# A change to a kernel

A Trainium2 kernel in raw Bass. Each change is traced through the code before it is run; then its result is given, and at the end why.

## The inputs

From the reference program:

~~~python
kernel_name = 'mk_seq_postln_d2_jaxref_r4_7f2bab'
~~~

The reference program's inputs, by name, type and shape:

~~~text
L0_attn_x: float32 [4, 1024, 256]
L0_attn_w_qkv: float32 [768, 256]
L0_attn_w_out: float32 [256, 256]
L0_ffn_W_r: float32 [256, 256]
L0_ffn_W_k: float32 [256, 256]
L0_ffn_W_v: float32 [256, 256]
L0_ffn_mu_r: float32 [256]
L0_ffn_mu_k: float32 [256]
L1_attn_Wq: float32 [256, 256]
L1_attn_bq: float32 [256]
L1_attn_Wk: float32 [256, 256]
L1_attn_bk: float32 [256]
L1_attn_Wv: float32 [256, 256]
L1_attn_bv: float32 [256]
L1_attn_Wo: float32 [256, 256]
L1_attn_bo: float32 [256]
L1_attn_random_features: float32 [16, 64]
L1_ffn_ln1_g: float32 [256]
L1_ffn_ln1_b: float32 [256]
L1_ffn_Wqkv: float32 [256, 768]
L1_ffn_Wproj: float32 [256, 256]
L1_ffn_ln2_g: float32 [256]
L1_ffn_ln2_b: float32 [256]
L1_ffn_Wgate: float32 [256, 8]
L1_ffn_W1: float32 [8, 256, 1024]
L1_ffn_b1: float32 [8, 1024]
L1_ffn_W2: float32 [8, 1024, 256]
L1_ffn_b2: float32 [8, 256]
~~~

## The kernel

This version passes the check below. Parts that the changes do not touch are left out, as marked.

~~~python
from collections import namedtuple
from contextlib import ExitStack
import numpy as np
import concourse.bass as bass
from concourse import mybir
ALU = mybir.AluOpType
ACT = mybir.ActivationFunctionType
AX = mybir.AxisListType
F32 = mybir.dt.float32
BF16 = mybir.dt.bfloat16
U32 = mybir.dt.uint32
P = 128
B, T, D = 4, 1024, 256
NT = T // P
NC = D // P
H, HD = 16, 16
HG = 4
NG = H // HG
# ... lines 19 to 25 left out
E_, F_, TOPK = 8, 1024, 2
N = B * T
CAP = 2 * N // E_
NF = F_ // P
CT = CAP // P
NEG = -2.0 ** 100
EPS = 1e-5
BANK = 512
# ... lines 34 to 36 left out
def semaphores(nc, ctx, prefix, names):
    made = {n: ctx.enter_context(nc.semaphore(f"{prefix}_{n}")) for n in names.split()}
    return named(dict(made, all=[h for n, h in made.items() if not n.endswith("_gathered")]))
# ... lines 40 to 42 left out
def clear(nc, sems):
    with nc.Block() as block:
        @block.gpsimd
        def _(pool):
            zero(pool, sems)
def dve_chain(dve, sem):
    count = [0]
    def link(ins):
        count[0] += 1
        ins.then_inc(sem, 1)
        dve.wait_ge(sem, count[0])
# ... lines 54 to 61 left out
class Script:
    RING = 4
    def __init__(self, windowed):
        def pieces(t, keys):
            if windowed:
                return [((2 * j, 2 * j + 1), 0, 0) for j in range(2)]
            first, last = (0, P * t + P) if keys else (P * t, T)
# ... lines 69 to 71 left out
        def prep(g):
            out = [("proj", g, 0)]
            for k in range(5):
                cuts = [(x, g, k) for x in ("rotate", "rot", "high", "rest", "mid", "low")] if k < 4 else []
                at = time.next_proj[min(g, 2)]
# ... lines 77 to 96 left out
        def beside(*lists):
            at = [(start + (i + 1) * (end - start) / len(x), n, i)
# ... lines 99 to 127 left out
        at = steps.index(("out", NG - 1, 0))
        steps[at:at] = [("back", 0), ("back", 1)]
        self.steps = steps
        self.order, self.bank, self.after = {}, {}, {}
        count, ring = {}, []
# ... lines 133 to 145 left out
        self.first = {}
# ... lines 147 to 152 left out
def attention(nc, u, s, over, windowed, later):
    plan = Script(windowed)
    filling = (WINDOWED if windowed else CAUSAL).scalar_repeats
    order = plan.order
# ... lines 157 to 159 left out
    def turned(x):
# ... lines 161 to 167 left out
    with nc.Block() as block:
        @block.sync
        def _(sp):
            for g in range(NG):
                sp.wait_ge(s.tr_read, order[("rows", g)] + 1)
                for j in range(3):
                    sp.dma_start(u.qk[g % 3][KS + j:KS + j + 1, 0:HG, :].rearrange("o h (t q) -> o (h t) q", q=P),
                                 u.mrow[32 * j:32 * j + 32, :]).then_inc(s.m_rows, 16)
            sp.wait_ge(s.m_rows, 48 * NG)
            sp.wait_ge(later, 16 * len(LATER_WEIGHTS))
        @block.tensor
        def _(pe):
            for x in plan.steps:
# ... lines 181 to 207 left out
                elif kind == "max":
# ... lines 209 to 220 left out
                    else:
                        h, last = heads[0], e == P * t + P
# ... lines 223 to 228 left out
                elif kind == "exp":
# ... lines 230 to 242 left out
                    else:
                        h, first = heads[0], a == P * t
# ... lines 245 to 257 left out
                elif kind == "values":
# ... lines 259 to 262 left out
                    first = a in (0, BANK) and (t == 0 or a > P * t) if windowed else t == 0
# ... lines 264 to 319 left out
        def _(dve):
            link = dve_chain(dve, s.chain)
            def rotate(x):
# ... lines 323 to 328 left out
                table = (slice(None), slice(2 * k, 2 * k + 2), slice(None))
# ... lines 330 to 332 left out
                halves = src.rearrange("p a (h d) -> p a h d", d=HD)
# ... lines 334 to 340 left out
            def cut(x):
# ... lines 342 to 345 left out
                half = 2 * HG
# ... lines 347 to 351 left out
                elif kind == "high":
                    i = 4 * g + k - 2
                    if i >= 0:
                        dve.wait_ge(s.tr_ready, order[("turn", i // 4, 2 * (i % 4) + 1)] + 1)
# ... lines 356 to 365 left out
            def parts_of_maxima(g):
# ... lines 367 to 371 left out
                if g:
                    dve.wait_ge(s.tr_ready, order[("rows", g - 1)] + 1)
# ... lines 374 to 379 left out
            for x in plan.steps:
# ... lines 381 to 399 left out
                elif kind == "out":
                    y = x[2]
                    dve.wait_ge(s.out_ready, n + 1)
# ... lines 403 to 406 left out
                    dve.tensor_tensor(
                        u.o[:, 4 * y:4 * y + 4, HG * HD * g:HG * HD * (g + 1)].rearrange("p t (h d) -> p t h d", h=HG),
                        r[:, :, :, 0:HD], u.rden[:, :, :].unsqueeze(3).broadcast_to([P, 4, HG, HD]),
                        ALU.mult).then_inc(s.out_read, 1)
        @block.gpsimd
        def _(pool):
            zero(pool, over)
            for i in range(4 * filling, 4 * NG):
                pool.wait_ge(s.cut, order[("high", i // 4, i % 4)] + 1)
                for d, x in repeats(i)[0]:
                    pool.tensor_copy(d, x)
                pool.wait_ge(s.cut, order[("mid", i // 4, i % 4)] + 1)
                for d, x in repeats(i)[1]:
                    ins = pool.tensor_copy(d, x)
                ins.then_inc(s.repeated, 1)
ATT_SEMS = ("back_ready pj_ready pj_read cut repeated tr_ready tr_read "
            "max_ready max_read m_parts m_rows exp_ready exp_done pv_done o_read out_ready out_read chain")
def constants():
# ... lines 425 to 427 left out
    def by_tile(x):
        return np.tile(x.reshape(NT, P, HD).transpose(1, 0, 2), HG).astype(np.float32)
# ... lines 430 to 434 left out
    return {
        "c_cos": by_tile(np.concatenate([cos, cos], -1)),
        "c_sin": by_tile(np.concatenate([-sin, sin], -1)),
        "c_id32": np.eye(P, dtype=np.float32),
        "c_tables": np.concatenate(
            [np.eye(P), mask_q, mask_q, mask_k, mask_k, np.where(f <= p, 0.0, NEG), np.where(f >= p, 0.0, NEG),
             f >= p], 1).astype(np.float32),
# ... lines 442 to 447 stand in the diff
def attention_buffers(nc, ctx, u):
    sbuf(nc, ctx, u, "cos", [P, NT, HG * HD])
    sbuf(nc, ctx, u, "sin", [P, NT, HG * HD])
    sbuf(nc, ctx, u, "id16", [P, P], BF16)
    sbuf(nc, ctx, u, "mask_q", [P, 2, WQ], BF16)
# ... lines 453 to 472 left out
    psum = u["psum"]
# ... lines 474 to 477 left out
def norm_stats(dve, y, u, tiles):
    for t in tiles:
        ins = dve.bn_stats(u.bn[:, t, :], y[:, t, :])
    return ins
def norm_variance(dve, link, u, s):
    for t in range(NT):
        ins = dve.bn_aggr(u.mv[:, t, :], u.bn[:, t, :])
    link(ins)
    dve.tensor_scalar(u.var[:, :], u.mv[:, :, 1], EPS, None, ALU.add).then_inc(s.var_ready, 1)
def norm_root(act, u, s, k):
    act.wait_ge(s.var_ready, k + 1)
    act.activation(u.lnv[:, :], u.var[:, :], ACT.Ln).then_inc(s.ln_done, 1)
    act.wait_ge(s.ln_done, k + 1)
    act.activation(u.root[:, :], u.lnv[:, :], ACT.Exp, scale=-0.5).then_inc(s.root_ready, 1)
def norm_apply(dve, link, y, out, u, s, k, half_ready=None):
    dve.wait_ge(s.root_ready, k + 1)
    link(dve.tensor_tensor(u.nt[:, :], u.root[:, :], u.root[:, :], ALU.mult))
    link(dve.tensor_tensor(u.nt[:, :], u.nt[:, :], u.var[:, :], ALU.mult))
    link(dve.tensor_scalar(u.nt[:, :], u.nt[:, :], -0.5, 1.5, ALU.mult, ALU.add))
    link(dve.tensor_tensor(u.rstd[:, :], u.root[:, :], u.nt[:, :], ALU.mult))
    for t in range(NT):
        ins = dve.tensor_scalar(out[:, t, :], y[:, t, :], u.mv[:, t, 0:1], u.rstd[:, t:t + 1],
                                ALU.subtract, ALU.mult)
        if half_ready is not None and t % 4 == 3:
            ins.then_inc(half_ready, 1)
    return ins
NORM_SEMS = " var_ready ln_done root_ready chain "
def turn_tiles(pe, src, u, s, chunks=range(NC), half_ready=None):
    for h in range(2):
        if half_ready is not None:
            pe.wait_ge(half_ready, h + 1)
        for c in chunks:
            for t in range(4):
                ins = pe.transpose(u.psum[:, 2 * c + h, P * t:P * t + P], src[:, 4 * h + t, P * c:P * c + P], u.id32[:, :])
            ins.then_inc(s.turned, 1)
def take_turned(act, dst, u, s, before, gain=None, offset=None, chunks=range(NC)):
    for h in range(2):
        for n, c in enumerate(chunks):
            act.wait_ge(s.turned, before + len(chunks) * h + n + 1)
            d = dst[:, c, BANK * h:BANK * h + BANK]
            if gain is None:
                act.activation(d, u.psum[:, 2 * c + h, :], ACT.Copy).then_inc(s.taken, 1)
            else:
                act.activation(d, u.psum[:, 2 * c + h, :], ACT.Identity, scale=gain[:, c:c + 1],
                               bias=offset[:, c:c + 1]).then_inc(s.taken, 1)
# ... lines 523 to 531 left out
    return x[:, 2 * k:2 * k + 2, :].rearrange("p t d -> p (t d)")
POST0_SEMS = ("turned taken pj_ready y_done x1_ready x2_ready mix_r mix_k r_ready r_abs r_exp r_ln r_used r_done k_ready k_done "
              "v_ready v_done sum_done") + NORM_SEMS
def scatter_slots(pool, u, slots_dram, gathered):
    for k in range(TOPK):
# ... lines 537 to 543 stand in the diff
        @block.gpsimd
        def _(pool):
            zero(pool, over)
            scatter_slots(pool, u, slots_dram, slots_gathered)
        @block.tensor
        def _(pe):
            turn_tiles(pe, u.o, u, s, chunks=(1,))
            for k in range(4):
                if k % 2 == 0:
                    pe.wait_ge(s.taken, k // 2 + 1)
                if k >= 2:
                    pe.wait_ge(s.y_done, k - 1)
# ... lines 556 to 575 left out
        def _(act):
# ... lines 577 to 579 left out
            for j in range(2):
# ... lines 581 to 583 left out
                for k in (2 * j, 2 * j + 1):
                    act.wait_ge(s.r_abs, k + 1)
                    act.activation(pair(u.r, k), pair(u.r, k), ACT.Exp, scale=-1.0).then_inc(s.r_exp, 1)
                for k in (2 * j, 2 * j + 1):
                    act.wait_ge(s.r_exp, k + 1)
                    act.activation(pair(u.r, k), pair(u.r, k), ACT.Ln, bias=u.one[:, :]).then_inc(s.r_ln, 1)
            for k in range(4):
                act.wait_ge(s.r_used, k + 1)
                act.activation(pair(u.r, k), pair(u.r, k), ACT.Exp).then_inc(s.r_done, 1)
# ... lines 593 to 595 left out
        def _(dve):
            link = dve_chain(dve, s.chain)
            dve.memset(u.x1t[:, :, 0:1], 0.0)
            for k in range(4):
                dve.wait_ge(s.pj_ready, k + 1)
                dve.tensor_tensor(pair(u.y, k), u.psum[:, 4 + k % 2, :], pair(u.src, k), ALU.add).then_inc(s.y_done, 1)
                dve.wait_ge(s.y_done, k + 1)
# ... lines 603 to 606 left out
            def mix(h, out, mu, done):
                span = slice(BANK * h, BANK * h + BANK)
                for c in range(NC):
                    dve.scalar_tensor_tensor(out[:, c, span], u.dx[:, c, span], mu[:, c:c + 1], u.x1t[:, c, span],
                                             ALU.mult, ALU.add).then_inc(done, 1)
            for h in range(2):
                dve.wait_ge(s.taken, 2 + 2 * h + 2)
# ... lines 614 to 623 left out
            for k in range(4):
# ... lines 625 to 629 left out
                dve.tensor_tensor(u.xt[:, c, BANK * h:BANK * h + BANK], pair(u.y, k), bank, ALU.mult).then_inc(s.k_done, 1)
# ... lines 631 to 644 left out
def linear_attention(nc, u, s, over):
    with nc.Block() as block:
# ... lines 647 to 702 left out
        def _(pool):
            zero(pool, over)
            pool.tensor_tensor(u.src[:, :, :], u.src[:, :, :], u.bo[:, :].unsqueeze(1).broadcast_to([P, NT, D]),
                               ALU.add).then_inc(s.res_ready, 1)
        @block.vector
        def _(dve):
# ... lines 709 to 741 left out
            dve.tensor_tensor(u.kvm[:, :, :], u.psum[:, 4, 0:D].rearrange("p (c x) -> p c x", c=NC),
                              u.blocks[:, :].unsqueeze(1).broadcast_to([P, NC, P]), ALU.mult).then_inc(s.kvm_done, 1)
# ... lines 744 to 747 left out
            for k in range(4):
                dve.wait_ge(s.out_ready, k + 1)
                dve.tensor_tensor(pair(u.y, k), u.psum[:, k, :], pair(u.src, k), ALU.add).then_inc(s.y_done, 1)
                dve.wait_ge(s.y_done, k + 1)
# ... lines 752 to 760 left out
def route(nc, b, u, s, over, x_dram, z_dram, x4_dram):
    with nc.Block() as block:
        @block.sync
        def _(sp):
            sp.dma_start(u.src[:, :, :], x_dram[bass.ds((b + 1) % B, 1), :, :].rearrange("o (t p) d -> p (o t) d", p=P)
                         ).then_inc(s.src_in, 16)
            sp.wait_ge(s.z_ready, 2)
            sp.dma_start(z_dram[bass.ds(b * T, T), :].rearrange("(t p) d -> p t d", p=P), u.z[:, :, :]
                         ).then_inc(s.z_out, 16)
            sp.wait_ge(s.x4_ready, 1)
            sp.dma_start(x4_dram[bass.ds(b * T, T), :].rearrange("(t p) d -> p t d", p=P), u.x3[:, :, :]
                         ).then_inc(s.z_out, 16)
            sp.wait_ge(s.z_out, 32)
            sp.wait_ge(s.src_in, 16)
        @block.tensor
        def _(pe):
            turn_tiles(pe, u.o, u, s, chunks=(1,))
            for k in range(4):
                if k % 2 == 0:
                    pe.wait_ge(s.taken, k // 2 + 1)
                if k >= 2:
                    pe.wait_ge(s.y_done, k - 1)
                pair_product(pe, u.psum[:, 4 + k % 2, :], u.xt, u.wproj, k).then_inc(s.pj_ready, 1)
            turn_tiles(pe, u.z, u, s, half_ready=s.z_ready)
            for t in range(NT):
                if t % 4 == 0:
                    pe.wait_ge(s.taken, 2 + t // 2 + 2)
# ... lines 788 to 802 left out
        def _(act):
            take_turned(act, u.xt, u, s, 0, chunks=(1,))
            norm_root(act, u, s, 0)
            take_turned(act, u.xt, u, s, 2, u.ln2g, u.ln2b)
            act.wait_ge(s.shifted, 1)
            act.activation(u.gexp[:, :, :], u.gexp[:, :, :], ACT.Exp).then_inc(s.exp_done, 1)
            take_turned(act, u.xt, u, s, 6)
        @block.vector
        def _(dve):
            link = dve_chain(dve, s.chain)
            for k in range(4):
                dve.wait_ge(s.pj_ready, k + 1)
                dve.tensor_tensor(pair(u.y, k), u.psum[:, 4 + k % 2, :], pair(u.x3, k), ALU.add).then_inc(s.y_done, 1)
                dve.wait_ge(s.y_done, k + 1)
                ins = norm_stats(dve, u.y, u, (2 * k, 2 * k + 1))
            link(ins)
# ... lines 819 to 825 stand in the diff
            link(dve.tensor_copy(lg[:, :, :].rearrange("p t e -> p (t e)"), u.psum[:, 6, 0:NT * E_]))
            for t in range(NT):
                ins = dve.max(top[:, t, :], lg[:, t, :])
            link(ins)
# ... lines 830 to 852 left out
            for k in range(TOPK):
                ins = dve.tensor_tensor(u.pick[:, k, :, :], u.is_it[:, k, :, :], pos, ALU.mult)
            link(ins)
            link(dve.tensor_reduce(u.place[:, :, :], u.pick[:, :, :, :], AX.X, ALU.add))
            link(dve.tensor_scalar(u.keep[:, :, :], u.place[:, :, :], float(CAP), None, ALU.is_le))
# ... lines 858 to 865 stand in the diff
            link(dve.tensor_tensor(u.before[:, :], u.before[:, :], u.count[:, :], ALU.add))
        @block.gpsimd
        def _(pool):
# ... lines 869 to 1039 stand in the diff
        sbuf(nc, ctx, u, name, shape, dtype)
    u["psum"] = ctx.enter_context(nc.psum_tensor("b_psum", [P, 8, BANK], F32))
def layer_buffers(nc, ctx, u):
    for name in "wout wr wk0 wv0 wq1 wk1 wv1 wo1 wproj".split():
        sbuf(nc, ctx, u, name, [P, NC, D])
# ... lines 1045 to 1054 left out
    sbuf(nc, ctx, u, "bg", [P, P])
    sbuf(nc, ctx, u, "kvm", [P, NC, P])
    sbuf(nc, ctx, u, "mt", [P, NC, P])
    sbuf(nc, ctx, u, "am", [P, NC, D])
    sbuf(nc, ctx, u, "x3", [P, NT, D])
# ... lines 1060 to 1069 stand in the diff
    def tiles(x):
        return x.rearrange("p a (t d) -> p (a t) d", d=D)
    flat = u["probs"][0][:, :, :].rearrange("p h t -> p (h t)")
    u["x1t"] = flat[:, 0:NC * (T + 1)].rearrange("p (c t) -> p c t", c=NC)
    u["xk"], u["xr"] = part(1, 0), part(1, 1)
    u["r"] = u["o"]
    u["dx"] = u["xt"]
# ... lines 1077 to 1087 stand in the diff
    count = len(names) + 5 + P // HD
    bf16_tables = (u.id16[:, :], u.mask_q[:, :, :], u.mask_k[:, :, :], u.causal_q[:, :], u.causal_k[:, :], u.upto[:, :])
    width = [P, 2 * WQ, 2 * WQ, P, P, P]
    tables = u.y[:, :, :].rearrange("p t d -> p (t d)")[:, 0:sum(width)]
    with nc.Block() as block:
        @block.sync
        def _(sp):
            sp.dma_start(u.src[:, :, :], a["x"][0:1, :, :].rearrange("o (t p) d -> p (o t) d", p=P)).then_inc(loaded, 16)
            for n in names:
                sp.dma_start(made[n][:], a[n]).then_inc(loaded, 16)
            sp.dma_start(tables, a["tables"]).then_inc(loaded, 16)
            for n in ("bk", "bv", "bo"):
# ... lines 1100 to 1124 stand in the diff
            dve.tensor_tensor(u.bg[:, :], u.psum[:, 4, 0:P], u.blocks[:, :], ALU.mult).then_inc(fixed, 1)
        @block.gpsimd
        def _(pool):
            for i in range(3):
# ... lines 1129 to 1162 stand in the diff
        att = semaphores(nc, ctx, "att", ATT_SEMS)
        mix = semaphores(nc, ctx, "mix", POST0_SEMS)
# ... lines 1165 to 1178 stand in the diff
                mixing(nc, u, mix, att, slots_dram, rt.slots_gathered)
# ... lines 1180 to 1220 stand in the diff
    x = {k: np.asarray(v) for k, v in inputs.items()}
    def rows(w):
        return np.ascontiguousarray(w.reshape(NC, P, -1).transpose(1, 0, 2))
    def cols(v):
        return np.ascontiguousarray(v.reshape(-1, P).T)
# ... lines 1226 to 1242 left out
    for name, table in constants().items():
# ... lines 1244 to 1251 left out
    return run(nc, [sent], core_ids=[0]).results[0]["out"]
~~~

## The check

Each version is built for the chip and then run in the instruction-level simulator with its race detector on. The run must end, and the outputs must be finite and agree with the reference within bounds. A version can fail by a data race, a semaphore race, a deadlock, NaN or inf, wrong values, a read of memory that it has not written, or a refusal by the build. The simulator fills memory that was never written with NaN and refuses most reads of bytes that still belong to an earlier tile.

## Change 1, to the kernel above

~~~diff
--- before.py
+++ after.py
@@ -442,6 +442,8 @@
         "c_blocks": (p // HD == f // HD).astype(np.float32),
         "c_iota": np.repeat(np.arange(E_, dtype=np.float32)[None], P, 0),
         "c_next_token": (P * np.arange(NT)[None] + p).astype(np.uint32),
+        "c_empty": np.repeat(np.stack([N + np.arange(P), 0 * np.arange(P)], 1).reshape(1, 2 * P), E_ * CT, 0).astype(np.uint32),
+        "c_spare_rows": np.zeros((P, D), np.float32),
     }
 def sbuf(nc, ctx, made, name, shape, dtype=F32):
     made[name] = ctx.enter_context(nc.sbuf_tensor(f"b_{name}", shape, dtype))
@@ -537,7 +539,7 @@
         for t in range(NT):
             pool.indirect_dma_start(
                 out=slots_dram, out_offset=bass.IndirectOffsetOnAxis(ap=u.write_at[:, k, t:t + 1], axis=0),
-                in_=u.token[:, t:t + 1], in_offset=None, bounds_check=E_ * CAP - 1, oob_is_err=False
+                in_=u.entry[:, k, t, :], in_offset=None, bounds_check=E_ * CAP - 1, oob_is_err=False
             ).then_inc(gathered, 16)
 def mixing(nc, u, s, over, slots_dram, slots_gathered):
     with nc.Block() as block:
@@ -819,7 +821,9 @@
             norm_variance(dve, link, u, s)
             norm_apply(dve, link, u.y, u.z, u, s, 0, half_ready=s.z_ready)
             dve.wait_ge(s.slots_gathered, 16 * TOPK * NT * (b + 1))
-            link(dve.tensor_copy(u.token[:, :], u.next_token[:, :]))
+            for k in range(TOPK):
+                ins = dve.tensor_copy(u.entry[:, k, :, 0], u.next_token[:, :])
+            link(ins)
             dve.tensor_scalar(u.next_token[:, :], u.next_token[:, :], float(T), None, ALU.add)
             dve.wait_ge(s.lg_ready, 1)
             lg, top = u.lg, u.top
@@ -858,8 +862,7 @@
             link(dve.tensor_scalar(u.place[:, :, :], u.place[:, :, :], float(CAP), -1.0, ALU.min, ALU.add))
             link(dve.scalar_tensor_tensor(u.place[:, :, :], u.expert[:, :, :], float(CAP), u.place[:, :, :],
                                           ALU.mult, ALU.add))
-            dve.tensor_copy(u.read_at[:, :, bass.ds(b * NT, NT)], u.place[:, :, :])
-            dve.tensor_tensor(u.gates[:, :, bass.ds(b * NT, NT)], u.gate[:, :, :], u.keep[:, :, :], ALU.mult)
+            dve.tensor_copy(u.entry[:, :, :, 1].bitcast(F32), u.gate[:, :, :])
             link(dve.tensor_scalar(u.keep[:, :, :], u.keep[:, :, :], -DROPPED, DROPPED, ALU.mult, ALU.add))
             dve.tensor_tensor(u.write_at[:, :, :], u.place[:, :, :], u.keep[:, :, :], ALU.add)
             link(dve.tensor_reduce(u.count[:, :], u.chosen[:, :, :].rearrange("p t e -> p e t"), AX.X, ALU.add))
@@ -869,171 +872,211 @@
             zero(pool, over)
             pool.wait_ge(s.y_done, 4)
             pool.tensor_tensor(u.x3[:, :, :], u.y[:, :, :], u.x3[:, :, :], ALU.add).then_inc(s.x4_ready, 1)
-MOE_SEMS = ("sliced b1_sliced w0_in w1_in x0_gathered x1_gathered b2_in turned taken h_ready h_done y_ready y_done y0_out y1_out")
-def load_expert(eng, e, j, u, w1_dram, w2_dram, sem):
-    eng.dma_start(u.w1[j][:, :, :], w1_dram[bass.ds(e, 1), :, :].rearrange("o (c p) f -> p (o c) f", p=P)).then_inc(sem, 16)
-    eng.dma_start(u.w2[j][:, :, :], w2_dram[bass.ds(e, 1), :, :].rearrange("o (n p) d -> p (o n) d", p=P)).then_inc(sem, 16)
-def gather_tokens(pool, j, ids, u, z_dram, sem):
+MOE_SEMS = ("consts_in w0_in w1_in rows_in floats entries_turned entries_taken x0_gathered x1_gathered turned taken "
+            "h_ready h_done y_ready y_added y_done " + " ".join(f"add{q}_done" for q in range(4)))
+def load_expert(sp, e, u, s, w1_dram, w2_dram):
+    sem = (s.w0_in, s.w1_in)[e % 2]
+    sp.dma_start(u.w1[e % 2][:, :, :], w1_dram[e:e + 1, :, :].rearrange("o (c p) f -> p (o c) f", p=P)).then_inc(sem, 16)
+    sp.dma_start(u.w2[e % 2][:, :, :], w2_dram[e:e + 1, :, :].rearrange("o (n p) d -> p (o n) d", p=P)).then_inc(sem, 16)
+def gather_tokens(pool, e, u, s, z_dram):
     for t in range(CT):
         pool.indirect_dma_start(
-            out=u.xg[j][:, t, :], out_offset=None, in_=z_dram,
-            in_offset=bass.IndirectOffsetOnAxis(ap=ids[:, t:t + 1], axis=0),
-            bounds_check=N - 1, oob_is_err=True).then_inc(sem, 16)
-def first_expert(nc, u, s, first, b1_dram, w1_dram, w2_dram, z_dram):
+            out=u.xg[e % 2][:, t, :], out_offset=None, in_=z_dram,
+            in_offset=bass.IndirectOffsetOnAxis(ap=u.ids[:, CT * e + t:CT * e + t + 1], axis=0),
+            bounds_check=N + P - 1, oob_is_err=True).then_inc((s.x0_gathered, s.x1_gathered)[e % 2], 16)
+def experts(nc, u, s, slots_gathered, slots_dram, z_dram, w1_dram, b1_dram, w2_dram, b2_dram, x4_dram):
+    added = (s.add0_done, s.add1_done, s.add2_done, s.add3_done)
+    weights_in = (s.w0_in, s.w1_in)
+    gathered = (s.x0_gathered, s.x1_gathered)
     with nc.Block() as block:
         @block.sync
         def _(sp):
-            sp.dma_start(u.b1[:, :], b1_dram).then_inc(first, 16)
-            load_expert(sp, 0, 0, u, w1_dram, w2_dram, first)
-            sp.wait_ge(first, 48)
-        @block.vector
-        def _(dve):
-            dve.tensor_copy(u.ids[:, 0:CT], u.slots[:, 0:CT]).then_inc(s.sliced, 1)
+            sp.dma_start(u.b1[:, :], b1_dram).then_inc(s.consts_in, 16)
+            sp.dma_start(u.b2b[:, :, :].rearrange("p e d -> p (e d)"),
+                         b2_dram.rearrange("e d -> (e d)").unsqueeze(0).partition_broadcast(P)
+                         .rearrange("p o d -> p (o d)")).then_inc(s.consts_in, 16)
+            load_expert(sp, 0, u, s, w1_dram, w2_dram)
+            sp.wait_ge(slots_gathered, 16 * TOPK * NT * (B + 1))
+            sp.dma_start(u.slot_rows[:, :, :], slots_dram.rearrange("(r p) o -> r p o", p=P)).then_inc(s.rows_in, 16)
+            load_expert(sp, 1, u, s, w1_dram, w2_dram)
+            for e in range(2, E_):
+                sp.wait_ge(s.y_ready, 4 * (e - 1))
+                load_expert(sp, e, u, s, w1_dram, w2_dram)
         @block.gpsimd
         def _(pool):
-            pool.wait_ge(s.sliced, 1)
-            gather_tokens(pool, 0, u.ids[:, 0:CT], u, z_dram, s.x0_gathered)
+            scatter_slots(pool, u, slots_dram, slots_gathered)
+            pool.wait_ge(s.entries_taken, 2)
+            gather_tokens(pool, 0, u, s, z_dram)
+            gather_tokens(pool, 1, u, s, z_dram)
+            for e in range(E_):
+                if e:
+                    for q in range(4):
+                        pool.wait_ge(added[q], 32 * e)
+                for q in range(4):
+                    pool.wait_ge(s.y_done, 4 * e + q + 1)
+                    for t in range(2):
+                        column = CT * e + 2 * q + t
+                        pool.indirect_dma_start(
+                            out=x4_dram, out_offset=bass.IndirectOffsetOnAxis(ap=u.ids[:, column:column + 1], axis=0),
+                            in_=u.ye[q][:, t, :], in_offset=None, bounds_check=N + P - 1, oob_is_err=True,
+                            compute_op=ALU.add).then_inc(added[q], 16)
+                    if q == 0 and e + 2 < E_:
+                        pool.wait_ge(s.turned, 4 * (e + 1))
+                        gather_tokens(pool, e + 2, u, s, z_dram)
+            for q in range(4):
+                pool.wait_ge(added[q], 32 * E_)
         @block.tensor
         def _(pe):
-            pe.wait_ge(s.x0_gathered, 16 * CT)
-            turn_tiles(pe, u.xg[0], u, s)
-        @block.scalar
-        def _(act):
-            take_turned(act, u.xgt, u, s, 0, u.ln2g, u.ln2b)
-    clear(nc, s)
-def experts(nc, i, u, s, z_dram, w1_dram, w2_dram, b2_dram, y_dram):
-    with nc.Block() as block:
-        @block.sync
-        def _(sp):
-            load_expert(sp, 2 * i + 1, 1, u, w1_dram, w2_dram, s.w1_in)
-            for j in range(2):
-                sp.dma_start(u.b2b[j][:, :], b2_dram[bass.ds(2 * i + j, 1), :].partition_broadcast(P)
-                             .rearrange("p o d -> p (o d)")).then_inc(s.b2_in, 16)
-            for q in range(CT):
-                if q == CT // 2:
-                    sp.wait_ge(s.y_ready, CT // 2)
-                    load_expert(sp, (2 * i + 2) % E_, 0, u, w1_dram, w2_dram, s.w0_in)
-                sp.wait_ge(s.y_done, q + 1)
-                sp.dma_start(y_dram[bass.ds(2 * CAP * i + 2 * P * q, 2 * P), :].rearrange("(t p) d -> p t d", p=P),
-                             u.ye[q % 2][:, :, :]).then_inc((s.y0_out, s.y1_out)[q % 2], 16)
-            sp.wait_ge(s.w0_in, 32)
-            for q in range(2):
-                sp.wait_ge((s.y0_out, s.y1_out)[q], 16 * CT // 2)
-        @block.gpsimd
-        def _(pool):
-            pool.wait_ge(s.sliced, 1)
-            gather_tokens(pool, 1, u.ids[:, 0:CT], u, z_dram, s.x1_gathered)
-            gather_tokens(pool, 0, u.ids[:, CT:2 * CT], u, z_dram, s.x0_gathered)
-        @block.tensor
-        def _(pe):
-            for j in range(2):
-                if j:
-                    pe.wait_ge(s.taken, 4)
-                    pe.wait_ge(s.w1_in, 32)
+            def turn(e):
+                pe.wait_ge(gathered[e % 2], 16 * CT * (e // 2 + 1))
+                for h in range(2):
+                    for c in range(NC):
+                        for t in range(4):
+                            ins = pe.transpose(u.psum[:, 4 + 2 * c + h, P * t:P * t + P],
+                                               u.xg[e % 2][:, 4 * h + t, P * c:P * c + P], u.id32[:, :])
+                        ins.then_inc(s.turned, 1)
+            pe.wait_ge(s.floats, 2)
+            for x in range(2):
+                pe.transpose(u.psum[:, x, 0:E_ * CT], u.slot_floats[:, x, :], u.id32[0:E_ * CT, 0:E_ * CT]
+                             ).then_inc(s.entries_turned, 1)
+            turn(0)
+            for e in range(E_):
+                pe.wait_ge(weights_in[e % 2], 32 * (e // 2 + 1))
                 for n in range(NF):
                     for h in range(2):
                         k = 2 * n + h
+                        if n == 0:
+                            pe.wait_ge(s.taken, 4 * e + 2 * h + 2)
                         if k >= 4:
-                            pe.wait_ge(s.h_done, 16 * j + k - 3)
+                            pe.wait_ge(s.h_done, 16 * e + k - 3)
+                        elif e:
+                            pe.wait_ge(s.y_added, 4 * (e - 1) + k + 1)
                         for c in range(NC):
-                            ins = pe.matmul(u.psum[:, k % 4, :], u.w1[j][:, c, P * n:P * n + P],
+                            ins = pe.matmul(u.psum[:, k % 4, :], u.w1[e % 2][:, c, P * n:P * n + P],
                                             u.xgt[:, c, BANK * h:BANK * h + BANK], start=(c == 0), stop=(c == NC - 1))
                         ins.then_inc(s.h_ready, 1)
-                pe.wait_ge(s.h_done, 16 * (j + 1))
-                for k in range(CT // 2):
-                    q = CT // 2 * j + k
-                    if k == 1:
-                        pe.wait_ge(s.x0_gathered if j else s.x1_gathered, 16 * CT * (i + 1 + j))
-                        turn_tiles(pe, u.xg[1 - j], u, s)
-                    if q >= 4:
-                        pe.wait_ge(s.y_done, q - 3)
+                if e + 1 < E_:
+                    turn(e + 1)
+                pe.wait_ge(s.h_done, 16 * (e + 1))
+                for q in range(4):
                     for t in range(2):
                         for n in range(NF):
-                            ins = pe.matmul(u.psum[:, 4 + k, D * t:D * t + D],
-                                            u.hid[:, n, P * (2 * k + t):P * (2 * k + t + 1)], u.w2[j][:, n, :],
+                            ins = pe.matmul(u.psum[:, q, D * t:D * t + D],
+                                            u.hid[:, n, P * (2 * q + t):P * (2 * q + t + 1)], u.w2[e % 2][:, n, :],
                                             start=(n == 0), stop=(n == NF - 1))
                     ins.then_inc(s.y_ready, 1)
         @block.scalar
         def _(act):
-            for j in range(2):
-                if j == 0:
-                    act.wait_ge(s.b1_sliced, 1)
-                else:
-                    act.wait_ge(s.y_ready, 4)
+            def take(e):
+                for h in range(2):
+                    for c in range(NC):
+                        act.wait_ge(s.turned, 4 * e + 2 * h + c + 1)
+                        act.activation(u.xgt[:, c, BANK * h:BANK * h + BANK], u.psum[:, 4 + 2 * c + h, :], ACT.Identity,
+                                       scale=u.ln2g[:, c:c + 1], bias=u.ln2b[:, c:c + 1]).then_inc(s.taken, 1)
+            act.wait_ge(s.consts_in, 32)
+            take(0)
+            for e in range(E_):
+                if e:
+                    act.wait_ge(s.y_ready, 4 * e)
                 for n in range(NF):
                     for h in range(2):
                         k = 2 * n + h
-                        act.wait_ge(s.h_ready, 16 * j + k + 1)
+                        act.wait_ge(s.h_ready, 16 * e + k + 1)
                         act.activation(u.hid[:, n, BANK * h:BANK * h + BANK], u.psum[:, k % 4, :], ACT.Gelu,
-                                       bias=u.b1s[:, j * NF + n:j * NF + n + 1]).then_inc(s.h_done, 1)
-                take_turned(act, u.xgt, u, s, 4 * j, u.ln2g, u.ln2b)
+                                       bias=u.b1[:, NF * e + n:NF * e + n + 1]).then_inc(s.h_done, 1)
+                if e + 1 < E_:
+                    take(e + 1)
         @block.vector
         def _(dve):
-            dve.tensor_copy(u.b1s[:, :], u.b1[:, bass.ds(2 * NF * i, 2 * NF)]).then_inc(s.b1_sliced, 1)
-            dve.tensor_copy(u.ids[:, :], u.slots[:, bass.ds(CT * (2 * i + 1), 2 * CT)]).then_inc(s.sliced, 1)
-            dve.wait_ge(s.b2_in, 32)
-            for q in range(CT):
-                j, k = divmod(q, CT // 2)
-                dve.wait_ge(s.y_ready, q + 1)
-                if q >= 2:
-                    dve.wait_ge((s.y0_out, s.y1_out)[q % 2], 16 * (q // 2))
-                dve.tensor_tensor(u.ye[q % 2][:, :, :], u.psum[:, 4 + k, :].rearrange("p (t d) -> p t d", t=2),
-                                  u.b2b[j][:, :].unsqueeze(1).broadcast_to([P, 2, D]), ALU.add).then_inc(s.y_done, 1)
-    clear(nc, s)
-COMBINE_SEMS = "sliced x4_in sum_done out_ready out_done " + " ".join(f"r{n}_gathered" for n in range(2 * NT)) + NORM_SEMS
-def combine(nc, i, u, s, x4_dram, y_dram, out_dram):
-    gathered = [h for n, h in s._asdict().items() if n.endswith("_gathered")]
+            dve.wait_ge(s.rows_in, 16)
+            dve.tensor_copy(u.slot_floats[:, 0, :], u.slot_rows[:, :, 0]).then_inc(s.floats, 1)
+            dve.tensor_copy(u.slot_floats[:, 1, :], u.slot_rows[:, :, 1].bitcast(F32)).then_inc(s.floats, 1)
+            dve.wait_ge(s.entries_turned, 1)
+            dve.tensor_copy(u.ids[:, :], u.psum[:, 0, 0:E_ * CT]).then_inc(s.entries_taken, 1)
+            dve.wait_ge(s.entries_turned, 2)
+            dve.tensor_copy(u.slot_gates[:, :], u.psum[:, 1, 0:E_ * CT]).then_inc(s.entries_taken, 1)
+            dve.wait_ge(s.entries_taken, 2)
+            dve.wait_ge(s.consts_in, 32)
+            for e in range(E_):
+                for q in range(4):
+                    dve.wait_ge(s.y_ready, 4 * e + q + 1)
+                    if e:
+                        dve.wait_ge(added[q], 32 * e)
+                    dve.tensor_tensor(u.ye[q][:, :, :], u.psum[:, q, :].rearrange("p (t d) -> p t d", t=2),
+                                      u.b2b[:, e:e + 1, :].broadcast_to([P, 2, D]), ALU.add).then_inc(s.y_added, 1)
+                    dve.wait_ge(s.y_added, 4 * e + q + 1)
+                    for t in range(2):
+                        column = CT * e + 2 * q + t
+                        ins = dve.tensor_scalar(u.ye[q][:, t, :], u.ye[q][:, t, :], u.slot_gates[:, column:column + 1],
+                                                None, ALU.mult)
+                    ins.then_inc(s.y_done, 1)
+LAST_SEMS = ("var_ready ln_done root_ready scale_ready out_ready out_done chain "
+             + " ".join(f"x{h}_in" for h in range(2 * B)))
+def last_norm(nc, u, s, x4_dram, out_dram):
+    halves = 2 * B
+    rows_in = [h for n, h in s._asdict().items() if n.startswith("x")]
     with nc.Block() as block:
-        @block.gpsimd
-        def _(pool):
-            pool.wait_ge(s.sliced, 1)
-            for j in range(2):
-                for t in range(NT):
-                    for k in range(TOPK):
-                        pool.indirect_dma_start(
-                            out=u.rows[j][:, TOPK * t + k, :], out_offset=None, in_=y_dram,
-                            in_offset=bass.IndirectOffsetOnAxis(ap=u.at[:, k, NT * j + t:NT * j + t + 1], axis=0),
-                            bounds_check=E_ * CAP - 1, oob_is_err=True).then_inc(gathered[NT * j + t], 16)
+        @block.sync
+        def _(sp):
+            def rows(dram, h):
+                return dram[BANK * h:BANK * h + BANK, :].rearrange("(t p) d -> p t d", p=P)
+            for h in range(halves):
+                sp.dma_start(u.rows[:, 4 * h:4 * h + 4, :], rows(x4_dram, h)).then_inc(rows_in[h], 16)
+            for h in range(halves):
+                sp.wait_ge(s.out_ready, h + 1)
+                sp.dma_start(rows(out_dram.rearrange("b t d -> (b t) d"), h), u.rows[:, 4 * h:4 * h + 4, :]
+                             ).then_inc(s.out_done, 16)
+            sp.wait_ge(s.out_done, 16 * halves)
         @block.scalar
         def _(act):
-            norm_root(act, u, s, 0)
-            norm_root(act, u, s, 1)
+            def apply(h):
+                act.wait_ge(s.scale_ready, h + 1)
+                for t in range(4):
+                    i = 4 * h + t
+                    ins = act.activation(u.rows[:, i, :], u.rows[:, i, :], ACT.Identity, scale=u.scales[:, i:i + 1],
+                                         bias=u.shifts[:, i:i + 1])
+                ins.then_inc(s.out_ready, 1)
+            for h in range(halves):
+                four = slice(4 * h, 4 * h + 4)
+                act.wait_ge(s.var_ready, h + 1)
+                act.activation(u.last_ln[:, four], u.last_var[:, four], ACT.Ln).then_inc(s.ln_done, 1)
+                act.wait_ge(s.ln_done, h + 1)
+                act.activation(u.last_root[:, four], u.last_ln[:, four], ACT.Exp, scale=-0.5).then_inc(s.root_ready, 1)
+                if h:
+                    apply(h - 1)
+            apply(halves - 1)
         @block.vector
         def _(dve):
             link = dve_chain(dve, s.chain)
-            dve.tensor_copy(u.at[:, :, :], u.read_at[:, :, bass.ds(2 * i * NT, 2 * NT)]).then_inc(s.sliced, 1)
-            link(dve.tensor_copy(u.gate_pair[:, :, :], u.gates[:, :, bass.ds(2 * i * NT, 2 * NT)]))
-            dve.wait_ge(s.x4_in, 32)
-            for j in range(2):
-                y = u.sums[j]
-                for t in range(NT):
-                    dve.wait_ge(gathered[NT * j + t], 16 * TOPK * (i + 1))
-                    for k in range(TOPK):
-                        dve.scalar_tensor_tensor(y[:, t, :], u.rows[j][:, TOPK * t + k, :],
-                                                 u.gate_pair[:, k, NT * j + t:NT * j + t + 1],
-                                                 y[:, t, :], ALU.mult, ALU.add).then_inc(s.sum_done, 1)
-                        dve.wait_ge(s.sum_done, TOPK * (NT * j + t) + k + 1)
-                    ins = norm_stats(dve, y, u, (t,))
+            def statistics(h):
+                dve.wait_ge(rows_in[h], 16)
+                for i in range(4 * h, 4 * h + 4):
+                    ins = dve.bn_stats(u.last_bn[:, i, :], u.rows[:, i, :])
                 link(ins)
-                norm_variance(dve, link, u, s)
-                norm_apply(dve, link, y, y, u, s, j, half_ready=s.out_ready)
-        @block.sync
-        def _(sp):
-            for j in range(2):
-                sp.dma_start(u.sums[j][:, :, :], x4_dram[bass.ds((2 * i + j) * T, T), :].rearrange("(t p) d -> p t d", p=P)
-                             ).then_inc(s.x4_in, 16)
-            for j in range(2):
-                for h in range(2):
-                    sp.wait_ge(s.out_ready, 2 * j + h + 1)
-                    sp.dma_start(out_dram[bass.ds(2 * i + j, 1), BANK * h:BANK * h + BANK, :]
-                                 .rearrange("o (t p) d -> p (o t) d", p=P), u.sums[j][:, 4 * h:4 * h + 4, :]
-                                 ).then_inc(s.out_done, 16)
-            sp.wait_ge(s.out_done, 64)
-    clear(nc, s)
+                for i in range(4 * h, 4 * h + 4):
+                    ins = dve.bn_aggr(u.last_mv[:, i, :], u.last_bn[:, i, :])
+                link(ins)
+                dve.tensor_scalar(u.last_var[:, 4 * h:4 * h + 4], u.last_mv[:, 4 * h:4 * h + 4, 1], EPS, None, ALU.add
+                                  ).then_inc(s.var_ready, 1)
+            def scale(h):
+                four = slice(4 * h, 4 * h + 4)
+                root, half = u.last_root[:, four], u.scales[:, four]
+                dve.wait_ge(s.root_ready, h + 1)
+                link(dve.tensor_tensor(half, root, root, ALU.mult))
+                link(dve.tensor_tensor(half, half, u.last_var[:, four], ALU.mult))
+                link(dve.tensor_scalar(half, half, -0.5, 1.5, ALU.mult, ALU.add))
+                link(dve.tensor_tensor(half, half, root, ALU.mult))
+                dve.scalar_tensor_tensor(u.shifts[:, four], u.last_mv[:, four, 0], -1.0, half, ALU.mult, ALU.mult
+                                         ).then_inc(s.scale_ready, 1)
+            statistics(0)
+            for h in range(1, halves):
+                statistics(h)
+                scale(h - 1)
+            scale(halves - 1)
 def lasting_buffers(nc, ctx, u):
     for name, shape, dtype in (
             ("y", [P, NT, D], F32), ("id32", [P, P], F32),
-            ("gates", [P, TOPK, B * NT], F32), ("read_at", [P, TOPK, B * NT], U32), ("gate", [P, TOPK, NT], F32),
+            ("entry", [P, TOPK, NT, 2], U32), ("write_at", [P, TOPK, NT], U32), ("gate", [P, TOPK, NT], F32),
             ("bn", [P, NT, 6], F32), ("mv", [P, NT, 2], F32), ("var", [P, NT], F32), ("lnv", [P, NT], F32),
             ("root", [P, NT], F32), ("nt", [P, NT], F32), ("rstd", [P, NT], F32),
             ("ln2g", [P, NC], F32), ("ln2b", [P, NC], F32)):
@@ -1060,10 +1103,9 @@
     for name, shape, dtype in (
             ("lg", [P, NT, E_], F32), ("top", [P, NT, 8], F32), ("topi", [P, NT, 8], U32), ("gexp", [P, NT, E_], F32),
             ("expert", [P, TOPK, NT], F32), ("is_it", [P, TOPK, NT, E_], F32), ("pick", [P, TOPK, NT, E_], F32),
-            ("place", [P, TOPK, NT], F32), ("keep", [P, TOPK, NT], F32), ("write_at", [P, TOPK, NT], U32),
+            ("place", [P, TOPK, NT], F32), ("keep", [P, TOPK, NT], F32),
             ("gsum", [P, NT], F32), ("count", [P, E_], F32), ("chosen", [P, NT, E_], BF16), ("before", [P, E_], BF16),
-            ("token", [P, NT], U32), ("next_token", [P, NT], U32), ("iota", [P, E_], F32), ("upto", [P, P], BF16), ("ones16", [P, P], BF16),
-            ("no_token", [E_ * CAP // P, P], U32)):
+            ("next_token", [P, NT], U32), ("iota", [P, E_], F32), ("upto", [P, P], BF16), ("ones16", [P, P], BF16)):
         sbuf(nc, ctx, u, name, shape, dtype)
     def part(i, j):
         return u["probs"][i][:, 2 * j:2 * j + 2, :]
@@ -1077,11 +1119,10 @@
     u["z"] = tiles(part(0, 0))
     u["qexp"], u["phq"], u["kx"] = part(0, 0), part(0, 1), tiles(part(1, 0))
 LATER_WEIGHTS = "wout wr wk0 wv0 wq1 wk1 wv1 wo1 wproj wqkv1".split()
-def set_up(nc, ctx, made, a, slots_dram, later):
+def set_up(nc, ctx, made, a, slots_dram, z_dram, x4_dram, later):
     u = named(made)
     loaded = ctx.enter_context(nc.semaphore("weights_in"))
     s = semaphores(nc, ctx, "first", "turned taken")
-    zeroed = ctx.enter_context(nc.semaphore("zeroed"))
     fixed = ctx.enter_context(nc.semaphore("fixed"))
     gram = ctx.enter_context(nc.semaphore("gram_ready"))
     names = "wqkv0 cos sin id32 blocks iota next_token mur muk bq ln1g ln1b ln2g ln2b wgate".split()
@@ -1100,25 +1141,26 @@
                 sp.dma_start(made[n][:, :], a[n].partition_broadcast(P).rearrange("p o d -> p (o d)")).then_inc(loaded, 16)
             for j in range(P // HD):
                 sp.dma_start(u.rft[:, HD * j:HD * j + HD], a["rft"]).then_inc(loaded, 16)
-            sp.wait_ge(zeroed, 1)
-            sp.dma_start(slots_dram.rearrange("(r p) o -> r (p o)", p=P), u.no_token[:, :]).then_inc(loaded, 16)
-            sp.wait_ge(loaded, 16 * (count + 1))
+            sp.dma_start(slots_dram.rearrange("(r p) o -> r (p o)", p=P), a["empty"]).then_inc(loaded, 16)
+            for dram in (z_dram, x4_dram):
+                sp.dma_start(dram[N:N + P, :], a["spare_rows"]).then_inc(loaded, 16)
+            sp.wait_ge(loaded, 16 * (count + 3))
             for n in LATER_WEIGHTS:
                 sp.dma_start(made[n][:], a[n]).then_inc(later, 16)
         @block.vector
         def _(dve):
-            dve.memset(u.no_token[:, :], 0).then_inc(zeroed, 1)
             for i in range(3):
                 dve.memset(u.v[i][:, :, :, HD:32], 1.0)
             dve.memset(u.before[:, :], 0.0)
             dve.memset(u.one[:, :], 1.0)
+            dve.memset(u.entry[:, :, :, 1], 0)
             dve.memset(u.ones16[:, :], 1.0)
-            dve.wait_ge(loaded, 16 * (count + 1))
+            dve.wait_ge(loaded, 16 * (count + 3))
             for i, t in enumerate(bf16_tables):
                 part = tables[:, sum(width[:i]):sum(width[:i + 1])]
                 dve.tensor_copy(t, part if width[i] == P else part.rearrange("p (h w) -> p h w", h=2))
-            dve.tensor_copy(u.token[:, :], u.next_token[:, :])
             for k in range(TOPK):
+                dve.tensor_scalar(u.entry[:, k, :, 0], u.next_token[:, 0:1].broadcast_to([P, NT]), float(N), None, ALU.add)
                 dve.tensor_scalar(u.write_at[:, k, :], u.next_token[:, :], float(T * k), None, ALU.add)
             dve.tensor_scalar(u.bq_plus[:, :], u.bq[:, :], 1.0, None, ALU.add).then_inc(fixed, 1)
             dve.wait_ge(gram, 1)
@@ -1129,34 +1171,16 @@
                 pool.memset(u.qk[i][KS:KS + 32, HG:2 * HG, :], 1.0)
         @block.tensor
         def _(pe):
-            pe.wait_ge(loaded, 16 * (count + 1))
+            pe.wait_ge(loaded, 16 * (count + 3))
             pe.matmul(u.psum[:, 4, 0:P], u.rft[:, :], u.rft[:, :], start=True, stop=True).then_inc(gram, 1)
             turn_tiles(pe, u.src, u, s)
         @block.scalar
         def _(act):
             take_turned(act, u.xt, u, s, 0)
-def table_of_slots(nc, ctx, u, slots_dram):
-    s = semaphores(nc, ctx, "table", "read floats turned taken")
-    with nc.Block() as block:
-        @block.sync
-        def _(sp):
-            sp.dma_start(u.slot_rows[:, :], slots_dram.rearrange("(r p) o -> r (p o)", p=P)).then_inc(s.read, 16)
-        @block.vector
-        def _(dve):
-            dve.wait_ge(s.read, 16)
-            dve.tensor_copy(u.slot_floats[:, :], u.slot_rows[:, :]).then_inc(s.floats, 1)
-            dve.wait_ge(s.turned, 1)
-            dve.tensor_copy(u.slots[:, 0:E_ * CT], u.psum[:, 0, 0:E_ * CT])
-            dve.tensor_copy(u.slots[:, E_ * CT:], u.psum[:, 0, 0:CT]).then_inc(s.taken, 1)
-        @block.tensor
-        def _(pe):
-            pe.wait_ge(s.floats, 1)
-            pe.transpose(u.psum[:, 0, 0:E_ * CT], u.slot_floats[:, :], u.id32[0:E_ * CT, 0:E_ * CT]).then_inc(s.turned, 1)
 def two_layers(nc, a, out):
-    slots_dram = nc.dram_tensor("slots", (E_ * CAP, 1), U32, kind="Internal").ap()
-    z_dram = nc.dram_tensor("normed", (N, D), F32, kind="Internal").ap()
-    x4_dram = nc.dram_tensor("before_last_norm", (N, D), F32, kind="Internal").ap()
-    y_dram = nc.dram_tensor("expert_rows", (E_ * CAP, D), F32, kind="Internal").ap()
+    slots_dram = nc.dram_tensor("slots", (E_ * CAP, 2), U32, kind="Internal").ap()
+    z_dram = nc.dram_tensor("normed", (N + P, D), F32, kind="Internal").ap()
+    x4_dram = nc.dram_tensor("before_last_norm", (N + P, D), F32, kind="Internal").ap()
     with ExitStack() as ctx:
         lasting = {}
         lasting_buffers(nc, ctx, lasting)
@@ -1165,14 +1189,14 @@
         lin = semaphores(nc, ctx, "lin", LIN_SEMS)
         rt = semaphores(nc, ctx, "route", ROUTE_SEMS)
         moe = semaphores(nc, ctx, "moe", MOE_SEMS)
-        comb = semaphores(nc, ctx, "comb", COMBINE_SEMS)
+        last = semaphores(nc, ctx, "last", LAST_SEMS)
         nc.scalar.preload_act_table_set("natural_log_exp_and_others")
         with ExitStack() as layer:
             made = dict(lasting)
             attention_buffers(nc, layer, made)
             layer_buffers(nc, layer, made)
             later = ctx.enter_context(nc.semaphore("later_weights_in"))
-            set_up(nc, ctx, made, a, slots_dram, later)
+            set_up(nc, ctx, made, a, slots_dram, z_dram, x4_dram, later)
             u = named(made)
             with nc.Fori(0, B) as b:
                 attention(nc, u, att, rt, True, later)
@@ -1180,41 +1204,32 @@
                 linear_attention(nc, u, lin, mix)
                 attention(nc, u, att, lin, False, later)
                 route(nc, b, u, rt, att, a["x"], z_dram, x4_dram)
-            with nc.Block() as block:
-                @block.gpsimd
-                def _(pool):
-                    scatter_slots(pool, u, slots_dram, rt.slots_gathered)
-                    pool.wait_ge(rt.slots_gathered, 16 * TOPK * NT * (B + 1))
         with ExitStack() as layer:
             made = dict(lasting)
             for i in range(2):
                 sbuf(nc, layer, made, f"w1{i}", [P, NC, F_])
                 sbuf(nc, layer, made, f"w2{i}", [P, NF, D])
                 sbuf(nc, layer, made, f"xg{i}", [P, CT, D])
-                sbuf(nc, layer, made, f"ye{i}", [P, 2, D])
-                sbuf(nc, layer, made, f"b2b{i}", [P, D])
-            for n in ("w1", "w2", "xg", "ye", "b2b"):
-                made[n] = [made[n + "0"], made[n + "1"]]
+            for q in range(4):
+                sbuf(nc, layer, made, f"ye{q}", [P, 2, D])
+            for n, count in (("w1", 2), ("w2", 2), ("xg", 2), ("ye", 4)):
+                made[n] = [made[f"{n}{i}"] for i in range(count)]
+            sbuf(nc, layer, made, "b2b", [P, E_, D])
             sbuf(nc, layer, made, "xgt", [P, NC, CAP])
             sbuf(nc, layer, made, "hid", [P, NF, CAP])
-            sbuf(nc, layer, made, "slot_rows", [E_ * CT, P], U32)
-            sbuf(nc, layer, made, "slot_floats", [E_ * CT, P])
-            sbuf(nc, layer, made, "slots", [P, (E_ + 1) * CT], U32)
-            sbuf(nc, layer, made, "ids", [P, 2 * CT], U32)
+            sbuf(nc, layer, made, "slot_rows", [E_ * CT, P, 2], U32)
+            sbuf(nc, layer, made, "slot_floats", [E_ * CT, 2, P])
+            sbuf(nc, layer, made, "ids", [P, E_ * CT], U32)
+            sbuf(nc, layer, made, "slot_gates", [P, E_ * CT])
             sbuf(nc, layer, made, "b1", [P, E_ * NF])
-            sbuf(nc, layer, made, "b1s", [P, 2 * NF])
-            sbuf(nc, layer, made, "at", [P, TOPK, 2 * NT], U32)
-            sbuf(nc, layer, made, "gate_pair", [P, TOPK, 2 * NT])
-            made["rows"] = [layer.enter_context(nc.sbuf_tensor(f"b_rows{i}", [P, TOPK * NT, D], F32)) for i in range(2)]
-            made["sums"] = [made["y"], layer.enter_context(nc.sbuf_tensor("b_sums1", [P, NT, D], F32))]
+            sbuf(nc, layer, made, "rows", [P, B * NT, D])
+            sbuf(nc, layer, made, "last_bn", [P, B * NT, 6])
+            sbuf(nc, layer, made, "last_mv", [P, B * NT, 2])
+            for name in "last_var last_ln last_root scales shifts".split():
+                sbuf(nc, layer, made, name, [P, B * NT])
             u = named(made)
-            first = layer.enter_context(nc.semaphore("first_expert_in"))
-            table_of_slots(nc, ctx, u, slots_dram)
-            first_expert(nc, u, moe, first, a["b1"], a["W1"], a["W2"], z_dram)
-            with nc.Fori(0, E_ // 2) as i:
-                experts(nc, i, u, moe, z_dram, a["W1"], a["W2"], a["b2"], y_dram)
-            with nc.Fori(0, B // 2) as i:
-                combine(nc, i, u, comb, x4_dram, y_dram, out)
+            experts(nc, u, moe, rt.slots_gathered, slots_dram, z_dram, a["W1"], a["b1"], a["W2"], a["b2"], x4_dram)
+            last_norm(nc, u, last, x4_dram, out)
 def kernel(**inputs):
     import concourse.bacc as bacc
     from concourse.bass_utils import run_bass_kernel_spmd as run
~~~

### Trace

1. The hunks in order.
- `constants`: adds `c_empty` [64, 256] U32 (pairs N+i, 0) and `c_spare_rows` [128, 256].
- `scatter_slots`: source becomes `u.entry[:, k, t, :]`, two words per row.
- `route` vector: `u.entry[..., 0]` gets token ids after `slots_gathered`; `u.entry[..., 1]` gets gate bits; `read_at` and `gates` go.
- `experts`: one unrolled block of 8 experts. It reads the slot table, turns it in PSUM banks 0 and 1, gathers into `xg`, and scatter-adds into `x4_dram`.
- `last_norm` replaces `combine`, with `rows` and x0..x7 semaphores.
- Buffers: `entry`, `write_at` lasting; `token`, `no_token` gone.
- `set_up`: loads `empty` and spare rows, count + 3.
- `two_layers`: DRAM shapes N+P; the final scatter moves into `experts`.

2. Setup counts. `count` covers names + 5 + P//HD: src, tables, bk, bv, bo are five. Three more DMAs follow: `empty` and two `spare_rows`. The waits are 16 * (count + 3). It closes. `slots_dram.rearrange("(r p) o -> r (p o)", p=P)` gives [64, 256], since E_*CAP = 8192 rows of 2 words. `c_empty` is np.repeat of [1, 256] by E_*CT = 64. The shapes match, and each of the 64 rows holds the pairs (N+p, 0) for p = 0..127.

3. Initial entries. `write_at` at set-up is next_token + T*k, so k=0 covers slots 0..1023 and k=1 covers 1024..2047. `entry[:, k, :, 0]` is next_token[:, 0:1] + N = N + p. The first scatter therefore writes spare ids (N+p, 0), the same pair as `c_empty`. `memset(u.entry[:, :, :, 1], 0)` has disjoint bytes from the column-0 writes. The next block begins after this one. It closes.

4. Are real slots written before or after those initial spare entries? `mixing` of trip 0 issues the initial scatter, and route of trip b writes `write_at` for trip b+1's scatter. Route b waits `slots_gathered` at 16*2*8*(b+1) = 256(b+1) before changing `entry[..., 0]`. At b=0 that is 256, met by the mixing of trip 0. The final scatter in `experts` brings it to 256*5 = 1280, and `sp.wait_ge(slots_gathered, 16 * TOPK * NT * (B + 1))` is 1280. It closes. The semaphore name ends in `_gathered`, so it is outside `.all` and survives clearing.

5. Does the gate write race with the scatter's read? `dve.tensor_copy(u.entry[:, :, :, 1].bitcast(F32), u.gate[:, :, :])` comes after the route DVE wait on slots_gathered, in the same queue. The source `u.gate` was written in omitted lines; the old line multiplied `u.gate` and `u.keep` here after links, so gate was complete. Dropping the `keep` product matters only for dropped tokens, whose write_at goes beyond the 8191 bound through DROPPED. The next trip's pool reads `entry` only in another block. `bitcast(F32)` on a strided U32 view keeps the element size at 4 bytes, so strides hold. The copy is F32 to F32, thus exact.

6. The DVE copy's neighbour: `link(dve.tensor_scalar(u.keep...))` rewrites keep in place. The old gates copy read keep; it is gone. `link` waits on its own count only, while the copy has no increment and an in-order queue. Its bytes are unused until the block ends. The `place` clamp is linked before `write_at` reads it. Closed.

7. Is a gate of a dropped token's slot a problem? Slots never filled keep (N+p, 0): gate 0, token N+p, where z_dram rows N..N+127 are zero from `spare_rows`. Gathers read zeros, the layer-norm affine gives ln2b, the result is finite, times gate 0 is 0, added to spare rows of x4. Indices within one scatter column: column t holds slots 128*r + p, filled or spare N+p. Spare ids are distinct by p, and tokens of one expert are distinct, so no index is repeated in one DMA. But the overwritten slot question arises: slots are written once for real. Closed.

8. Expert table. `slot_rows` [64, P, 2] is fed by `slots_dram.rearrange("(r p) o -> r p o", p=P)`. `slot_floats[:, 0, :]` converts U32 ids up to 4223 to float, exact. `[:, 1, :]` copies gate bits as F32. PE waits `floats` 2. It transposes [64, 128] to [128, 64] at banks 0 and 1: `u.psum[:, x, 0:64]`. `ids` column r, partition p equals slot 128r+p. DVE copies bank 0 after `entries_turned` 1, while PE may write bank 1: different banks. The fp32 transpose passes bit values of normal gates exactly enough.

9. Are banks 0 and 1 free when PE begins expert 0? First matmul k=0, e=0 writes bank 0 with no wait on `entries_taken`. PE does wait `pe.wait_ge(gathered[0], 128)` in `turn(0)`, and the gather is issued after `pool.wait_ge(s.entries_taken, 2)`. So bank reads finished first, transitively. It closes.

10. Gather of z rows: `z_dram` was written by sync DMAs in route, which waits `z_out` 32. `x4_dram` likewise. Both precede. The wait on `slots_gathered` 1280 also orders the table read after every scatter. Weights loading in SP for expert 1 waits nothing, which is the first use of `w1[1]`. SBUF for these buffers reuses the freed layer memory; the final scatter reads `entry` and `write_at`, both in lasting buffers. The LATER weights were waited in attention. Closed.

11. xg reuse. At q == 0 of e, `pool.wait_ge(s.turned, 4 * (e + 1))` means turn(e) is complete, so gather e+2 may overwrite `xg[e % 2]`. PE waits gathered[e%2] at 128*(e//2+1): e=2 gives 256. Two gathers on one semaphore never overlap: x0 for e+2 issues after turn(e), which waited for the full count. Weights: SP waits y_ready 4*(e-1) for e=2, that is 4, expert 0 finished. Correct. `w0_in` counts 32 per expert.

12. Deadlock test. For e=0, pool waits y_done 1, which needs y_ready 1, needs PE past turn(1), needs gather 1, issued already. For e=1, PE turn(2) before y of expert 1 needs gather 2, issued in pool e=0 after q=0 with turned 4. Fine. At e=0 pool has no added wait; at e=1 it waits added[q] 32, all issued. Ends at e=7: turn is skipped and gather is skipped from e=6. `take(e + 1)` in ACT follows the sixteen GELUs; PE's turn(e+1) writes banks 4..7 after its matmuls, and take(e) finished, since PE waited `taken` 4e+4. `xgt` is overwritten by take(e+1) after turned 4(e+1)+1, which PE posts after its expert-e matmuls in order. Closed.

13. `hid` reuse: ACT waits y_ready 4*e before expert e. PSUM banks 0..3: y(e-1) in bank q is read by DVE with `y_added`; PE for k<4 waits 4*(e-1)+k+1. Bank k%4 waits h_done 16e+k-3. The y product waits h_done 16(e+1). Each is exact.

14. `ye[q]`: DVE waits added[q] 32*e before overwriting. DVE adds, waits `y_added`, multiplies in place, and the final `ins` posts y_done. The t=0 multiply precedes t=1 in the strict FIFO queue. The two scatters of one q share added[q], and only the full 32 is awaited.

15. Do the accumulating DMAs race? Within expert e, all eight scatters run together on `x4_dram`. Tokens of one expert are distinct because top-2 picks distinct experts, so real rows differ. Spare rows: column r, partition p holds N+p when empty. Two columns of the same expert, both partly empty, both hold N+p for the same p. These concurrent read-modify-writes of x4 row N+p are unordered: q=0's and q=1's scatters, and t=0 and t=1 of one q. Capacity totals 8192 slots with exactly 8192 picks, so any imbalance leaves empties; average use of 1024 per expert, with one at say 900 leaves 124 empties, all in the last column, 900..1023, where p = 4..127: distinct. An expert below 896 gives empties in two columns with the same p.

16. Does that count as a race? CAP = 2N/E_ = 1024 is the mean load, so random routing commonly gives some expert below 896 only if imbalance exceeds 12 percent. A post-norm token stream with a learnt gate often deviates so. Added values are zero and the rows are never read, so values stay right. The race detector however sees two accesses to one location. For indirect DMAs, whether it uses actual rows or the whole `x4_dram` is not shown. If it took the whole tensor, even the design's ordinary concurrent scatters would be flagged; the earlier kernel's concurrent `slots_dram` scatters passed, with disjoint addresses. That evidence concerns plain writes, while accumulation reads too.

17. `last_norm`. x4 reads begin after the block, whose pool waits added[q] 256. Rows filter: `n.startswith("x")` picks x0_in..x7_in only; in declared order. Statistics h waits 16. ACT apply(h) reads scales after scale_ready and rows in place; DVE bn_stats of h was finished by the link. `out_ready` h+1 precedes the output DMA. The shared `out_done` is awaited only at the full 128. Scale reads `last_mv`, linked. Root: ACT's Ln after var_ready. Gelu then Ln is a table change by the build. Last values: shifts = -mean*rstd. Correct. `half` chain is linked; shifts reads it after the link.

18. Space: `rows` 32 KiB, w1 2×8, w2 2×8, xg 2×8, ye 4×2, b2b 8, xgt 8, hid 32 (8*1024*4), y 8 and small tables: about 32+16+16+16+8+8+8+32+8 = 144 KiB plus roughly 5. Well below the limit. Semaphores: MOE 20, last 15, combine's 16 rows plus others are gone, so the number falls.

19. Legality: `entry[..., 1]` memset on U32, `tensor_scalar` with a broadcast input in SBUF, transposes of 64 partitions by a [64, 64] identity, all legal. The `b2_dram` broadcast is [P, 2048], matching `b2b`. `b2b[:, e:e + 1, :]` broadcast to [P, 2, D] is fine.

20. Weighing. Every count closes. The riskiest access is the set of concurrent accumulate-scatters on `x4_dram`; real rows are disjoint within an expert and experts are separated by `pool.wait_ge(added[q], 32 * e)`. What remains is the spare row N+p shared between two nearly empty columns of one expert, harmless in value but unordered. The forecast leans to a pass, with a data race as the alternative.

Verdict before the run: it passes the check (chance of passing: 66 in 100).

### Result

The version failed with a data race.

~~~text
RaceCondition: Single-core race (core 0)
READ(before_last_norm) without proper synchronization with prior op WRITE(before_last_norm) that updates moe_add0_done to 16, but this READ only waited on moe_add0_done >= 0. Both are SDMA packets (numbered per (queue, engine) ring, over the whole run, in the order their producers registered them): prior is packet #96 on SWDGE queue 0 (qPoolDynamic) engine 0; current is packet #97 on SWDGE queue 0 (qPoolDynamic) engine 0: same ring (engine 0), but no packet from #96 up to (not including) #97 carries DMB, and a bit on the later packet itself orders nothing before it. Remedy: DMB on the earlier  [cut]
Prior Instruction I-7014 :  PL DMACopy out=[dt.float32@before_last_norm_set:[[256, 4224], [1, 256]]] in=[dt.float32@b_ye0_set:[[512, 128], [1, 256]], dt.uint32@b_ids_set:[[64, 128], [1, 1]], R[Pool_val_4223_7012]] queue=qPoolDynamic mode=Copy oob_is_err=True cce_op=AluOpType.add single_packet=False ant_dge_precooked=False  update:S[moe_add0_done]+=16
Current Instruction I-7017 :  PL DMACopy out=[dt.float32@before_last_norm_set:[[256, 4224], [1, 256]]] in=[dt.float32@b_ye0_set+256:[[512, 128], [1, 256]], dt.uint32@b_ids_set+1:[[64, 128], [1, 1]], R[Pool_val_4223_7015]] queue=qPoolDynamic mode=Copy oob_is_err=True cce_op=AluOpType.add single_packet=False ant_dge_precooked=False  update:S[moe_add0_done]+=16
~~~

## Trying a fix

Steps 15 and 16 name it: concurrent accumulating scatters into `x4_dram`. I-7014 and I-7017 are expert 0's q=0 scatters, `t` 0 and 1; the later READ waited only for `moe_add0_done` >= 0. Each scatter must await its predecessor's full count, across `t` and `q` alike.

~~~diff
--- before.py
+++ after.py
@@ -917,4 +917,8 @@
                     for t in range(2):
                         column = CT * e + 2 * q + t
+                        if t:
+                            pool.wait_ge(added[q], 32 * e + 16)
+                        elif q:
+                            pool.wait_ge(added[q - 1], 32 * e + 32)
                         pool.indirect_dma_start(
                             out=x4_dram, out_offset=bass.IndirectOffsetOnAxis(ap=u.ids[:, column:column + 1], axis=0),
~~~

Each accumulate now starts after the previous one has landed: 32e + 16 within a pair, 32e + 32 between pairs, and the kept wait between experts. This holds for real and spare rows, or for a whole-tensor rule. Only issued DMAs are awaited, so no new cycle of waits appears, and no buffer or semaphore is added. The remaining risk is a second fault later in `experts` or in `last_norm`. Chance of passing: 85 in 100.

The patched version passed the check.

The run confirms that the added waits at `32 * e + 16` and `32 * e + 32` satisfy the check; the patched version was not run on a chip. They are real order, so the patch cures the fault. It gives up all overlap among the eight scatters of an expert, also where rows differ. The kept `if e:` loop now needs only `added[3]`. Whether the detector compares rows or the whole tensor stays open.

## Why change 1 failed

An accumulate reads its destination and writes it later. Within one ring a read after an earlier write is not ordered, and across engines nothing is; the Trainium skill's DMA page leaves the completion semaphore as the order a kernel author has. Before the change no DMA accumulated: `combine` gathered from `y_dram` and added on the Vector engine, with its waits on `gathered`.

Both instructions print the whole tensor as `out`. The checker may compare that extent rather than the rows, which the message does not settle; row overlap in this pair would need expert 0 to fill at most 127 slots.

On a chip the loss needs the same bytes. An expert's real tokens are distinct, given distinct top-2 picks, and experts were already separated by `32 * e`. Only spare rows N+p can coincide; they receive zeros and `last_norm` skips them. Where an expert fills fewer than 896 slots, those accumulates do touch the same bytes unordered, but the printed code points to no wrong output value; this was not run on a chip.

The trace in hindsight. Steps 15 and 16 reached the place and then let it go. Step 15 confines the trouble to "two columns of the same expert, both partly empty". Step 16 leans on the concurrent `slots_dram` scatters of the passing kernel, then notes that "accumulation reads too": that plain writes passed does not show that accumulates will.

Step 20 nonetheless rests on `pool.wait_ge(added[q], 32 * e)`, which stands only before each expert's first scatter and orders none of its eight against each other. At e = 0 it is absent. The loop, with no wait between `t` 0 and 1, showed this before the run. The patched version adds the missing waits inside that loop and passes.

Step 16 also calls the spare rows "never read"; each accumulate aimed at them reads them, though `last_norm` does not. Step 8's "exactly enough" for gates through the fp32 transpose was asserted without a source. Step 10 says that the weight load for expert 1 "waits nothing", but SP issues it behind `sp.wait_ge(slots_gathered, 16 * TOPK * NT * (B + 1))`; the slip is harmless. Among the counts that hold are `32 * E_` = 256 and the 20 and 15 semaphores.

To carry over. When plain DMA scatters or gathers become accumulating DMAs into one DRAM tensor, treat each as a read as well as a write, and look for a completion wait between every two that may touch the same bytes. Disjoint row indices may spare the values on the chip.
